# A change to a kernel

A Trainium2 kernel in raw Bass. Each change is traced through the code before it is run; then its result is given, and at the end why.

## The inputs

The reference program's inputs, by name, type and shape:

~~~text
x: float32 [8, 128, 256]
ctx_1024: float32 [8, 128, 128]
g_xattn: float32 [1]
g_ffn: float32 [1]
L0_xattn_Wq: float32 [256, 256]
L0_xattn_bq: float32 [256]
L0_xattn_Wk: float32 [128, 256]
L0_xattn_bk: float32 [256]
L0_xattn_Wv: float32 [128, 256]
L0_xattn_bv: float32 [256]
L0_xattn_Wkv_dca: float32 [128, 512]
L0_xattn_bkv_dca: float32 [512]
L0_xattn_qn_w: float32 [16]
L0_xattn_qn_b: float32 [16]
L0_xattn_kn_w: float32 [16]
L0_xattn_kn_b: float32 [16]
L0_xattn_kn_dca_w: float32 [16]
L0_xattn_kn_dca_b: float32 [16]
L0_xattn_Wo: float32 [256, 256]
L0_xattn_bo: float32 [256]
L0_ffn_W_up: float32 [1024, 256]
L0_ffn_b_up: float32 [1024]
L0_ffn_W_down: float32 [128, 1024]
L0_ffn_b_down: float32 [128]
L0_ffn_W_q: float32 [1024, 128]
L0_ffn_keys: float32 [8, 45, 2, 64]
L0_ffn_down_embed: float32 [2048, 128]
L0_ffn_up_embed: float32 [2048, 256]
~~~

## The kernel

This version passes the check below. Parts that the changes do not touch are left out, as marked.

~~~python
from contextlib import ExitStack
import concourse.bass as bass
from concourse import mybir
def gated_xattn_peer_kernel(
    nc: bass.Bass,
    x: bass.AP,
    x_t: bass.AP,
    y_t: bass.AP,
    gates: bass.AP,
    w_q: bass.AP,
    b_q: bass.AP,
    w_kv: bass.AP,
    b_kv: bass.AP,
    ln_wb: bass.AP,
    w_o: bass.AP,
    b_o: bass.AP,
    w_up_t: bass.AP,
    b_up: bass.AP,
    w_down_t: bass.AP,
    b_down: bass.AP,
    w_ret: bass.AP,
    keys_t: bass.AP,
# ... lines 23 to 26 left out
):
# ... lines 28 to 31 left out
    ALU = mybir.AluOpType
    ACT = mybir.ActivationFunctionType
    X = mybir.AxisListType.X
    P = 128
    B, S, D = x.shape
    DY, KEYS = y_t.shape[1:]
    DCA = 16
    MAIN = KEYS - DCA
    H, HD = 16, D // 16
    G = D // P
    HG = H // G
    DC = w_up_t.shape[1]
    NC = DC // P
    NK = keys_t.shape[2]
    NH, K = 8, 8
    HK = NH * K
    NE = 2048
    EC = NE // P
    PAIRS = P // 2
    QP = 16
    EPS_X, EPS_QK = 1e-5, 1e-6
    SCALE = HD ** -0.5
    ctx = ExitStack()
    with ctx:
        def sb(name, shape, dt=f32):
            return ctx.enter_context(nc.sbuf_tensor(name, shape, dt))
        def ps(name, shape, dt=f32):
            return ctx.enter_context(nc.psum_tensor(name, shape, dt))
        def sem(name):
            return ctx.enter_context(nc.semaphore(name))
# ... lines 62 to 64 left out
        side_mask = sb("side_mask", [P, 2])
# ... lines 66 to 71 left out
        bqkv = sb("bqkv", [P, 3 * D])
# ... lines 73 to 81 left out
        keys_sb = sb("keys_sb", [P, 8, NK])
        simw = sb("simw", [P, 2 * NH * NK])
        down_sb = sb("down_sb", [P, EC, P])
        up_sb = sb("up_sb", [P, EC, D])
        means = sb("means", [P, 6, H])
        area = sb("area", [P, 4 * H * P + B * H * 2 * (HD + 1) + 4 * D])
# ... lines 88 to 90 left out
        def heads_area(i, h):
            return area[:, i * H * P:(i + 1) * H * P].rearrange("p (h c) -> p h c", h=h)
        def mask_area(i, a):
            return area[:, i * PAIRS * P // 2:(i + 1) * PAIRS * P // 2].bitcast(bf16).rearrange("p (a b) -> p a b", a=a)
# ... lines 95 to 98 left out
        SUM = HD
        o = 4 * H * P
        v_ext = area[:, o:o + B * H * 2 * (HD + 1)].rearrange("p (b h s d) -> p b h s d", b=B, h=H, s=2)
        o += B * H * 2 * (HD + 1)
        bv_side = area[:, o:o + 2 * D].rearrange("p (s n) -> p s n", s=2)
        o += 2 * D
        ctx_part = area[:, o:o + 2 * D].rearrange("p (h s d) -> p h s d", h=H, s=2)
        wq_sb = area2[:, 0:512].rearrange("p (g n) -> p g n", g=G)
# ... lines 107 to 113 left out
        wret_sb = area4[:, 0:1024].rearrange("p (c n) -> p c n", n=P)
# ... lines 115 to 177 left out
        bank = [ps(f"bank{i}", [P, 512]) for i in range(4)]
        wide = ps("wide", [P, 2048])
        bank += [wide[:, i * 512:(i + 1) * 512] for i in range(4)]
        bank = [b[:, :] for b in bank]
        made = {}
        def s(name):
            if name not in made:
                made[name] = ctx.enter_context(nc.semaphore(name))
            return made[name]
        def reuse(eng, name, count):
            if not isinstance(count, int) or count > 0:
                eng.wait_ge(s(name), count)
        def wait_apart(eng, name):
            eng.sem_inc(s(name), 1)
        class Chain:
            def __init__(self, eng, name):
                self.eng, self.sem, self.base, self.n = eng, s(name), 0, 0
            def link(self, ins, meanwhile=None):
                self.n += 1
                ins.then_inc(self.sem, 1)
                if meanwhile:
                    meanwhile()
                self.eng.wait_ge(self.sem, self.base + self.n)
        def steps(eng, body, ahead, chain=None, behind=0):
            for t in range(-ahead, 1 + behind):
                n0 = chain.n if chain else 0
                body(t)
            count = chain.n - n0 if chain else 0
            before = chain.base + chain.n if chain else 0
            with eng.Fori(1 + behind, B - ahead) as t:
                if chain:
                    chain.base, chain.n = t * count + (before - (1 + behind) * count), 0
                body(t)
                assert not chain or chain.n == count
            if chain:
                chain.base, chain.n = before + (B - ahead - 1 - behind) * count, 0
            for t in range(B - ahead, B + behind):
                body(t)
        def there(t):
            return not isinstance(t, int) or 0 <= t < B
        sides = ((0, 0, MAIN), (1, MAIN, KEYS))
        z_bank = (5, 6, 3, 4)
        pair_bank = (5, 6, 7, 5)
        block = ctx.enter_context(nc.Block())
        @block.sync
        def _(sp):
            def load_tile(t):
                reuse(sp, "v_ps", t)
                sp.dma_start(x_tile[:, :, :], x_t[bass.ds(t, 1)].rearrange("a p g n -> (a p) g n")).then_inc(s("tile_in"), 16)
                sp.dma_start(y_main[:, 0:MAIN], y_t[bass.ds(t, 1), :, 0:MAIN].rearrange("a p n -> (a p) n")).then_inc(s("tile_in"), 16)
                sp.dma_start(y_dca[:, MAIN:P], y_t[bass.ds(t, 1), :, MAIN:P].rearrange("a p n -> (a p) n")).then_inc(s("tile_in"), 16)
            sp.dma_start(wq_sb[:, :, :], w_q.rearrange("(g p) n -> p g n", p=P)).then_inc(s("wqkv_in"), 16)
            sp.dma_start(wkv_sb[:, :, :], w_kv.rearrange("a p n -> p a n")).then_inc(s("wqkv_in"), 16)
            sp.dma_start(bqkv[:, 0:D], b_q.unsqueeze(0).broadcast_to([P, D])).then_inc(s("wqkv_in"), 16)
            sp.dma_start(bqkv[0:MAIN, D:3 * D], b_kv[0:1, :].broadcast_to([MAIN, 2 * D])).then_inc(s("wqkv_in"), 16)
            sp.dma_start(bqkv[MAIN:P, D:3 * D], b_kv[1:2, :].broadcast_to([DCA, 2 * D])).then_inc(s("wqkv_in"), 16)
            sp.dma_start(x1[:, :, :], x.rearrange("b p n -> p b n")).then_inc(s("x_in"), 16)
            sp.wait_ge(s("y_zero"), 2)
            load_tile(0)
            sp.dma_start(gate_in[:, :], gates.unsqueeze(0).broadcast_to([P, 2])).then_inc(s("gate_in"), 16)
            sp.dma_start(bo_t[:, :], b_o.unsqueeze(0).broadcast_to([P, D])).then_inc(s("gate_in"), 16)
            sp.dma_start(wb[:, :], ln_wb).then_inc(s("wb_in"), 16)
            sp.dma_start(wo_sb[:, :, :], w_o.rearrange("(g p) n -> p g n", p=P)).then_inc(s("wo_in"), 16)
            sp.dma_start(wup_sb[:, :, :], w_up_t.rearrange("(g p) n -> p g n", p=P)).then_inc(s("ffn_in"), 16)
            sp.dma_start(bup_sb[:, :], b_up).then_inc(s("ffn_in"), 16)
            sp.dma_start(wdown_sb[:, :, :], w_down_t.rearrange("(c p) n -> p c n", p=P)).then_inc(s("ffn_in"), 16)
            sp.dma_start(bdown_sb[:, :], b_down).then_inc(s("ffn_in"), 16)
            sp.dma_start(wret_sb[:, :, :], w_ret.rearrange("(c p) n -> p c n", p=P)).then_inc(s("ret_in"), 16)
            sp.dma_start(keys_sb[:, :, :], keys_t).then_inc(s("ret_in"), 16)
            sp.dma_start(down_sb[:, :, :], down_t.rearrange("p (c r) -> p c r", r=P)).then_inc(s("ret_in"), 16)
            sp.dma_start(up_sb[:, :, :], up.rearrange("(c r) n -> r c n", r=P)).then_inc(s("ret_in"), 16)
            with sp.Fori(1, B) as t:
                load_tile(t)
            def spread_lo(t):
                row = lo_scratch[bass.ds(t, 1)]
                sp.wait_ge(s("lo_ready"), t + 1)
                for side in range(2):
                    sp.dma_start(row[:, :, side, :].rearrange("a j k -> (a j) k"),
                                 lo_bf[side * PAIRS:(side + 1) * PAIRS, :]).then_inc(s("lo_stored"), 16)
                sp.wait_ge(s("lo_stored"), (t + 1) * 32)
                reuse(sp, "pick_r_ready", t)
                sp.dma_start(lo_all[:, :, :].rearrange("p a b -> p (a b)"),
                             row.rearrange("a j s k -> a (j s k)").broadcast_to([P, PAIRS * P])).then_inc(s("lo_all_in"), 16)
            def store(t):
                sp.wait_ge(s("y_ready"), t + 1)
                sp.dma_start(out[bass.ds(t, 1)].rearrange("a p n -> (a p) n"), y_out[:, :]).then_inc(s("y_stored"), 16)
            def experts(t):
                if there(t + 2):
                    spread_lo(t + 2)
                if there(t):
                    store(t)
            steps(sp, experts, 2)
            sp.wait_ge(s("y_stored"), 16 * B)
# ... lines 271 to 294 left out
            pool.tensor_tensor(x1[:, :, :], x1[:, :, :], bo_t[:, :].unsqueeze(1).broadcast_to([P, B, D]), ALU.add).then_inc(s("x1_ready"), 1)
# ... lines 296 to 304 left out
            def rstd_x1(t):
                pool.wait_ge(s("var1_ready"), t + 1)
                reuse(pool, "xn1_ready", t)
                pool.tensor_tensor(rstd1[:, :], var1[:, :], minus_half[:, 0:1], ALU.pow).then_inc(s("rstd1_ready"), 1)
            def attention(t):
                if there(t - 1):
                    rstd_x1(t - 1)
                if there(t + 1):
                    diagonals(t + 1)
# ... lines 314 to 317 left out
        def _(act):
# ... lines 319 to 321 left out
            def squares(t):
                act.wait_ge(s("qk_ready"), t + 1)
                reuse(act, "qk_ss_ready", t)
                act.activation(qk_sq[:, :, :], qk[:, :, :], ACT.Square).then_inc(s("qk_sq_ready"), 1)
# ... lines 326 to 347 left out
            def take_ctx(t):
                act.wait_ge(s("ctx_t_ps"), t + 1)
                reuse(act, "attn_ps", t)
                act.activation(ctx_t[:, :, :].rearrange("p g c -> p (g c)"), bank[3][:, 0:D], ACT.Copy).then_inc(s("ctx_t_ready"), 1)
            def take_xn1(t):
                act.wait_ge(s("xn1_t_ps"), t + 1)
                act.activation(xn1_t[:, :, bass.ds(t * P, P)], bank[3][:, 0:D].rearrange("p (g c) -> p g c", c=P),
                               ACT.Copy).then_inc(s("xn1_t_ready"), 1)
            def attention(t):
                if there(t):
                    exps(t)
# ... lines 359 to 362 left out
                if there(t):
                    take_prob(t)
                if there(t - 1):
                    take_xn1(t - 1)
                if there(t):
                    take_ctx(t)
            steps(act, attention, 2, behind=1)
            act.wait_ge(s("ffn_in"), 64)
            act.wait_ge(s("simw_ps"), 2)
            for side in range(2):
                for odd in range(2):
                    act.activation(simw[:, side * NH * NK:(side + 1) * NH * NK].rearrange("p (h o k) -> p h o k", o=2, k=NK)[:, :, odd, :],
                                   bank[3 + side + 2 * odd][:, 0:NH // 2 * NK].rearrange("p (h k) -> p h k", k=NK), ACT.Copy).then_inc(s("simw_ready"), 1)
            def silu_up(t, half):
                reuse(act, "down_ps", t)
                act.wait_ge(s("up_ps"), 2 * t + half + 1)
                for c in range(NC // 2):
                    i = half * NC // 2 + c
                    last = act.activation(h_t[:, i, :], bank[3 + half][:, c * P:(c + 1) * P], ACT.Silu, bias=bup_sb[:, i:i + 1])
                last.then_inc(s("h_t_ready"), 1)
            def take_hp(t):
                act.wait_ge(s("down_ps"), t + 1)
                act.activation(hp_t[:, bass.ds(t * P, P)], bank[2][:, 0:P], ACT.Identity, bias=bdown_sb[:, 0:1]).then_inc(s("hp_ready"), 1)
                reuse(act, "sim_ps", t)
                act.activation(hp[:, :], bank[2][:, 0:P], ACT.Identity, bias=bdown_sb[:, 0:1]).then_inc(s("hp_ready"), 1)
            def part_z(t, part, q):
                left = ("z_ps", "z_rest_ps", "z_low_ps")[part]
                if part == q == 0:
                    reuse(act, "z_sel_ps", 4 * t)
                act.wait_ge(s(left), 4 * t + q + 1)
                act.activation(z_part[:, part, :, 4 * q:4 * q + 4].rearrange("p t c -> p c t"),
                               bank[z_bank[q]].rearrange("p (c t) -> p c t", t=P),
                               ACT.Copy).then_inc(s(("z_top_ready", "z_mid_ready", "z_low_ready")[part]), 1)
            def exp_best(t):
                act.wait_ge(s("bshift_ready"), t + 1)
                reuse(act, "by_token_ready", t)
                act.activation(bexp[:, :, :], bshift[:, :, :], ACT.Exp).then_inc(s("bexp_ready"), 1)
# ... lines 400 to 408 left out
            def tanh_act(t):
                act.wait_ge(s("act_in_ready"), t + 1)
                reuse(act, "wt_hi_ready", t)
                act.activation(act_tanh[:, :], act_in[:, :], ACT.Tanh, scale=0.5).then_inc(s("act_tanh_ready"), 1)
# ... lines 413 to 421 left out
            def numbers(t):
                act.wait_ge(s("part_ready"), t + 1)
                reuse(act, "by_k_ps", t)
                act.activation(by_token[:, 0, :, :], part_u[:, 0:1, :].broadcast_to([P, 2, HK]), ACT.Copy)
                act.activation(by_token[:, 1, 0, :], part_u[:, 1, :], ACT.Copy)
                act.activation(by_token[:, 1, 1, :], part_u[:, 1, :], ACT.Copy, bias=float(EC)).then_inc(s("numbers_ready"), 1)
            def experts(t):
                if there(t + 2):
                    silu_up(t + 2, 0)
                if there(t):
                    tanh_act(t)
                if there(t + 2):
                    silu_up(t + 2, 1)
                if there(t + 1):
                    part_z(t + 1, 0, 0)
                    part_z(t + 1, 0, 1)
                if there(t + 2):
                    take_hp(t + 2)
                if there(t + 1):
                    for part, q in ((1, 0), (1, 1), (0, 2), (2, 0), (2, 1), (0, 3)):
                        part_z(t + 1, part, q)
                    take_by_k(t + 1)
                if there(t):
                    take_wt(t, 0)
                    take_wt(t, 1)
                if there(t + 1):
                    part_z(t + 1, 1, 2)
                    part_z(t + 1, 1, 3)
                if there(t):
                    take_wt(t, 2)
                    take_wt(t, 3)
                if there(t + 1):
                    part_z(t + 1, 2, 2)
                    part_z(t + 1, 2, 3)
                if there(t + 2):
                    exp_best(t + 2)
                    numbers(t + 2)
            steps(act, experts, 2)
        @block.vector
        def _(dve):
            chain = Chain(dve, "dve_step")
            link = chain.link
            dve.wait_ge(s("wqkv_in"), 80)
            tensors = [wq_sb[:, 0, :], wq_sb[:, 1, :], wkv_sb[:, 0, 0:D], wkv_sb[:, 1, 0:D], bqkv[:, 0:D], bqkv[:, D:2 * D]]
            tensors = [a.rearrange("p (h d) -> p h d", d=HD) for a in tensors]
            for i, a in enumerate(tensors):
                last = dve.tensor_reduce(means[:, i, :], a, X, ALU.add)
            link(last)
            link(dve.tensor_scalar(means[:, :, :], means[:, :, :], 1.0 / HD, None, ALU.mult))
            for i, a in enumerate(tensors):
                last = dve.tensor_tensor(a, a, means[:, i, :].unsqueeze(2).broadcast_to([P, H, HD]), ALU.subtract)
            last.then_inc(s("wqk_ready"), 1)
            dve.wait_ge(s("side_mask_ready"), 1)
            for side in range(2):
                dve.tensor_scalar(bv_side[:, side, :], bqkv[:, 2 * D:3 * D], side_mask[:, side:side + 1], None, ALU.mult)
            dve.tensor_copy(v_ext[:, :, :, :, SUM].rearrange("p b h s -> p (b h) s"), side_mask[:, :].unsqueeze(1).broadcast_to([P, B * H, 2]))
            dve.wait_ge(s("mean_ps"), 1)
            for g in range(G):
                last = dve.tensor_tensor(wq_sb[:, g, :], wq_sb[:, g, :], bank[0][:, 0:D], ALU.subtract)
            last.then_inc(s("wq_ready"), 1)
            dve.wait_ge(s("x_in"), 16)
            for t in range(B):
                last = dve.bn_stats(xstat[:, t, :], x1[:, t, :])
            link(last)
            for t in range(B):
                last = dve.bn_aggr(xmv[:, t, :], xstat[:, t, :])
            link(last)
            dve.tensor_scalar(xvar[:, :], xmv[:, :, 1], EPS_X, None, ALU.add).then_inc(s("xvar_ready"), 1)
            dve.wait_ge(s("gate_ready"), 1)
            dve.wait_ge(s("ident_ready"), 1)
            dve.tensor_scalar(minus_ident[:, :], ident[:, :], -1.0, None, ALU.mult).then_inc(s("minus_ident_ready"), 1)
            dve.tensor_scalar(half_gate[:, :], gate[:, 1:2], 0.5, None, ALU.mult)
            dve.tensor_scalar(bo_t[:, :], bo_t[:, :], gate[:, 0:1], None, ALU.mult).then_inc(s("bo_ready"), 1)
            def bias_qkv(t):
                dve.wait_ge(s("qk_ps"), t + 1)
# ... lines 497 to 518 left out
            def norm_qk(t):
                reuse(dve, "qk_t_ps", t)
                dve.tensor_tensor(qkn[:, :, :], qk[:, :, :], root[:, :].unsqueeze(2).broadcast_to([P, 2 * H, HD]),
                                  ALU.mult).then_inc(s("qkn_ready"), 1)
# ... lines 523 to 535 left out
            def take_context(t):
                pv = [bank[1 + g][:, 0:HG * 2 * (HD + 1)].rearrange("p (h s d) -> p h s d", h=HG, s=2) for g in range(G)]
                for g in range(G):
                    dve.wait_ge(s("pv_ps"), G * t + g + 1)
                    last = dve.reciprocal(rsum[:, g * HG:(g + 1) * HG, :], pv[g][:, :, :, SUM])
                link(last)
                for g in range(G):
                    hs = slice(g * HG, (g + 1) * HG)
                    reuse(dve, "ctx_ready", t)
                    last = dve.tensor_tensor(ctx_part[:, hs, :, :], pv[g][:, :, :, 0:HD],
                                             rsum[:, hs, :].unsqueeze(3).broadcast_to([P, HG, 2, HD]), ALU.mult)
                last.then_inc(s("pv_read"), 1)
                dve.wait_ge(s("pv_read"), t + 1)
                reuse(dve, "ctx_t_ps", t)
                dve.tensor_tensor(ctx_sb[:, :].rearrange("p (h d) -> p h d", d=HD), ctx_part[:, :, 0, :], ctx_part[:, :, 1, :],
                                  ALU.add).then_inc(s("ctx_ready"), 1)
            def residual(t):
                row = x1[:, bass.ds(t, 1), :]
                dve.wait_ge(s("attn_ps"), t + 1)
                dve.scalar_tensor_tensor(row, bank[0][:, 0:D].unsqueeze(1), gate[:, 0:1], row, ALU.mult, ALU.add).then_inc(s("x1_done"), 1)
                dve.wait_ge(s("x1_done"), t + 1)
                wait_apart(dve, "dve_passed")
                link(dve.bn_stats(stat1[:, :], row.rearrange("p a n -> p (a n)")))
                wait_apart(dve, "dve_passed")
                link(dve.bn_aggr(mv1[:, :], stat1[:, :]))
                reuse(dve, "rstd1_ready", t)
                dve.tensor_scalar(var1[:, :], mv1[:, 1:2], EPS_X, None, ALU.add).then_inc(s("var1_ready"), 1)
            def norm_x1(t):
                dve.wait_ge(s("rstd1_ready"), t + 1)
                reuse(dve, "xn1_t_ps", t)
                dve.tensor_scalar(xn1[:, :].unsqueeze(1), x1[:, bass.ds(t, 1), :], mv1[:, 0:1], rstd1[:, :], ALU.subtract, ALU.mult).then_inc(s("xn1_ready"), 1)
            def attention(t):
                if there(t):
                    softmax_shift(t)
# ... lines 570 to 575 left out
                if there(t + 2):
                    var_qk(t + 2)
                    norm_qk(t + 2)
                if there(t):
                    take_context(t)
            dve.wait_ge(s("xrstd_ready"), 1)
            dve.wait_ge(s("x1_ready"), 1)
            steps(dve, attention, 2, chain, behind=1)
            def top_keys(t):
                dve.wait_ge(s("sim_ps"), t + 1)
                wait_apart(dve, "dve_passed")
                sims = [bank[side][:, h * NK:(h + 1) * NK] for side in range(2) for h in range(NH)]
                for i, sim in enumerate(sims):
                    last = dve.max(top_v[:, i, :], sim)
                link(last)
                wait_apart(dve, "dve_passed")
                for i, sim in enumerate(sims):
                    last = dve.max_index(top_i[:, i, :], top_v[:, i, :], sim)
                last.then_inc(s("top_ready"), 1)
                dve.tensor_tensor(sums[:, :, :, :], top_v[:, 0:NH, :].unsqueeze(3).broadcast_to([P, NH, K, K]),
                                  top_v[:, NH:2 * NH, :].unsqueeze(2).broadcast_to([P, NH, K, K]), ALU.add)
                dve.wait_ge(s("top_ready"), t + 1)
                link(dve.tensor_copy(top_f[:, :, :], top_i[:, :, :].rearrange("p g a -> p a g")))
                wait_apart(dve, "dve_passed")
            def top_experts(t):
                for h in range(NH):
                    last = dve.max(best[:, h, :], sums[:, h, :, :].rearrange("p a b -> p (a b)"))
                link(last)
                dve.tensor_tensor(bshift[:, :, :], best[:, :, :], best[:, :, 0:1].broadcast_to([P, NH, K]), ALU.subtract).then_inc(s("bshift_ready"), 1)
                for h in range(NH):
                    last = dve.max_index(pick[:, h, :], best[:, h, :], sums[:, h, :, :].rearrange("p a b -> p (a b)"))
                link(last)
                flat = pick[:, :, :].rearrange("p h k -> p (h k)")
                dve.tensor_scalar(pick2[:, 0, :], flat, 3, None, ALU.logical_shift_right)
                link(dve.tensor_scalar(pick2[:, 1, :], flat, K - 1, None, ALU.bitwise_and))
                link(dve.tensor_copy(pick2f[:, :].rearrange("p (k s h) -> p k s h", s=2, h=NH), pick2[:, :, :].rearrange("p s (h k) -> p k s h", k=K)))
                link(dve.tensor_tensor(one_hot[:, :, :], iota8[:, :, :], pick2f[:, :].unsqueeze(1).broadcast_to([P, K, 2 * HK]), ALU.is_equal))
                def sum_exps():
                    dve.wait_ge(s("bexp_ready"), t + 1)
                    dve.tensor_reduce(bsum[:, :], bexp[:, :, :], X, ALU.add)
                def invert_sums():
                    dve.reciprocal(brec[:, :], bsum[:, :])
                def probabilities():
                    reuse(dve, "by_k_ps", t)
                    for side in range(2):
                        last = dve.tensor_tensor(by_token[:, 2, side, :].rearrange("p (h k) -> p h k", k=K), bexp[:, :, :],
                                                 brec[:, :].unsqueeze(2).broadcast_to([P, NH, K]), ALU.mult)
                    last.then_inc(s("by_token_ready"), 1)
                link(dve.tensor_tensor(chosen[:, :, :].rearrange("p a (k g) -> p a k g", k=K), one_hot[:, :, :].rearrange("p a (k g) -> p a k g", k=K),
                                       top_f[:, :, :].unsqueeze(2).broadcast_to([P, K, K, 2 * NH]), ALU.mult))
                sum_exps()
                link(dve.tensor_reduce(side_i[:, :, :, :].rearrange("p k s h -> p (k s h)"), chosen[:, :, :].rearrange("p a x -> p x a"), X, ALU.add))
                invert_sums()
                link(dve.scalar_tensor_tensor(expert_u[:, :].rearrange("p (h k) -> p k h", k=K), side_i[:, :, 0, :], float(NK), side_i[:, :, 1, :],
                                              ALU.mult, ALU.add))
                reuse(dve, "numbers_ready", t)
                dve.tensor_scalar(part_u[:, 0, :], expert_u[:, :], P - 1, None, ALU.bitwise_and)
                dve.tensor_scalar(part_u[:, 1, :], expert_u[:, :], 7, None, ALU.logical_shift_right).then_inc(s("part_ready"), 1)
                probabilities()
                dve.wait_ge(s("part_ready"), t + 1)
                reuse(dve, "lo_stored", 32 * t)
                dve.tensor_copy(lo_bf[:, :], part_u[:, 0, :]).then_inc(s("lo_ready"), 1)
            def mask_rows(t):
                dve.wait_ge(s("lo_all_in"), 16 * (t + 1))
                reuse(dve, "z_sel_ps", 4 * t)
                dve.tensor_scalar(pick_r[:, :, :], lo_all[:, :, :], iota_p[:, 0:1], None, ALU.is_equal).then_inc(s("pick_r_ready"), 1)
            def mask_hi(t):
                dve.wait_ge(s("by_k_ready"), 4 * (t + 1))
                reuse(dve, "wt_hi_ready", t)
                dve.tensor_tensor(pick_hi[:, :, :], lo_hi_k[:, 1:2, :].broadcast_to([P, 2 * EC, PAIRS]), iota_hi[:, :, :],
                                  ALU.is_equal).then_inc(s("pick_hi_ready"), 1)
            def mask_k(t, quarter):
                rows = slice(quarter * P // 4, (quarter + 1) * P // 4)
                reuse(dve, "wt_e_ps", 4 * t)
                last = dve.tensor_tensor(pick_k[:, rows, :], lo_hi_k[:, 0:1, :].broadcast_to([P, P // 4, PAIRS]), iota_lo[:, rows, :], ALU.is_equal)
                if quarter == 3:
                    last.then_inc(s("pick_k_ready"), 1)
            def select_z(t):
                dve.wait_ge(s("pick_hi_ready"), t + 1)
                for q in range(4):
                    dve.wait_ge(s("z_sel_ps"), 4 * t + q + 1)
                    for side in range(2):
                        rows = slice(side * PAIRS, (side + 1) * PAIRS)
                        last = dve.tensor_tensor(z_sel[rows, q * QP:(q + 1) * QP, :],
                                                 bank[pair_bank[q]].rearrange("p (j s c) -> p j s c", s=2, c=EC)[rows, :, side, :],
                                                 pick_hi[rows, side * EC:(side + 1) * EC, q * QP:(q + 1) * QP].rearrange("p c j -> p j c"), ALU.mult)
                    last.then_inc(s("z_sel_read"), 1)
                dve.wait_ge(s("z_sel_read"), 4 * (t + 1))
                link(dve.tensor_reduce(z_k[:, :], z_sel[:, :, :], X, ALU.add))
                dve.tensor_tensor(act_in[:, :], z_k[:, :], prob_k[:, :], ALU.mult).then_inc(s("act_in_ready"), 1)
            def weights(t, meanwhile):
                meanwhile(0)
                dve.wait_ge(s("act_tanh_ready"), t + 1)
                link(dve.scalar_tensor_tensor(wt[:, :], act_tanh[:, :], 1.0, act_in[:, :], ALU.add, ALU.mult), lambda: meanwhile(1))
                link(dve.tensor_copy(wt_part[:, 0, :], wt[:, :]))
                link(dve.tensor_tensor(wt_rest[:, :], wt[:, :], wt_part[:, 0, :], ALU.subtract), lambda: meanwhile(2))
                link(dve.tensor_copy(wt_part[:, 1, :], wt_rest[:, :]))
                reuse(dve, "wt_e_ps", 4 * t)
                link(dve.tensor_tensor(wt_part[:, 2, :], wt_rest[:, :], wt_part[:, 1, :], ALU.subtract), lambda: meanwhile(3))
                for part in range(3):
                    last = dve.tensor_tensor(wt_hi[:, part, :, :], pick_hi[:, :, :],
                                             wt_part[:, part:part + 1, :].broadcast_to([P, 2 * EC, PAIRS]), ALU.mult)
                last.then_inc(s("wt_hi_ready"), 1)
            def finish(t):
                dve.wait_ge(s("out_ps"), t + 1)
                reuse(dve, "y_stored", 16 * t)
                dve.scalar_tensor_tensor(y_out[:, :].unsqueeze(1), bank[2][:, 0:D].unsqueeze(1), half_gate[:, 0:1], x1[:, bass.ds(t, 1), :],
                                         ALU.mult, ALU.add).then_inc(s("y_ready"), 1)
            def experts(t):
                if there(t):
                    select_z(t)
                    weights(t, lambda i: mask_k(t, i))
                if there(t + 1):
                    mask_rows(t + 1)
                    mask_hi(t + 1)
                if there(t + 2):
                    top_keys(t + 2)
                    top_experts(t + 2)
                if there(t):
                    finish(t)
            dve.wait_ge(s("iota_ready"), 1)
            steps(dve, experts, 2, chain)
        @block.tensor
        def _(pe):
            mm = pe.matmul
            def transpose(to, what):
                return pe.transpose(to, what, ident[:, :])
            def qkv(t):
# ... lines 704 to 708 left out
                for i, (to, done) in enumerate(((bank[1][:, D:2 * D], "qk_ps"), (bank[2][:, 0:D], "v_ps"))):
                    cols = slice(i * D, (i + 1) * D)
                    mm(to, y_main[:, :], wkv_sb[:, 0, cols], start=True, stop=False)
                    mm(to, y_dca[:, :], wkv_sb[:, 1, cols], start=False, stop=True).then_inc(s(done), 1)
            def turn_qk(t):
                flat = qkn[:, :, :].rearrange("p h d -> p (h d)")
                pe.wait_ge(s("qkn_ready"), t + 1)
                reuse(pe, "ctx_t_ready", t - 1)
                reuse(pe, "k_t_ready", 2 * t)
                for i in range(2 * G):
                    last = transpose(bank[3][:, i * P:(i + 1) * P], flat[:, i * P:(i + 1) * P])
                last.then_inc(s("qk_t_ps"), 1)
            def scores(t):
                pe.wait_ge(s("q_t_ready"), t + 1)
                for g in range(G):
                    pe.wait_ge(s("k_diag_ready"), G * t + g + 1)
                    reuse(pe, "prob_t_ready", G * t + (g + 1 - G))
                    for half in range(2):
                        last = mm(bank[4 + 2 * g + half], q_t[:, g, :],
                                  k_diag[:, g, half * HG // 2:(half + 1) * HG // 2, :].rearrange("p h c -> p (h c)"), start=True, stop=True)
                    last.then_inc(s("scores_ready"), 1)
# ... lines 730 to 735 left out
            def context(t):
                pe.wait_ge(s("v_ready"), min(t + 3, B) if isinstance(t, int) else t + 3)
                for g in range(G):
                    pe.wait_ge(s("prob_t_ready"), G * t + g + 1)
# ... lines 740 to 743 left out
            def turn_ctx(t):
                pe.wait_ge(s("ctx_ready"), t + 1)
                pe.wait_ge(s("k_t_ready"), 2 * min(t + 2, B) if isinstance(t, int) else 2 * (t + 2))
                reuse(pe, "xn1_t_ready", t)
                for g in range(G):
                    last = transpose(bank[3][:, g * P:(g + 1) * P], ctx_sb[:, g * P:(g + 1) * P])
                last.then_inc(s("ctx_t_ps"), 1)
            def project(t):
                pe.wait_ge(s("ctx_t_ready"), t + 1)
                reuse(pe, "x1_done", t)
                for g in range(G):
                    last = mm(bank[0][:, 0:D], ctx_t[:, g, :], wo_sb[:, g, :], start=g == 0, stop=g == G - 1)
                last.then_inc(s("attn_ps"), 1)
            def turn_xn1(t):
                pe.wait_ge(s("xn1_ready"), t + 1)
                pe.wait_ge(s("k_t_ready"), 2 * min(t + 3, B) if isinstance(t, int) else 2 * (t + 3))
                pe.wait_ge(s("ctx_t_ready"), t + 1)
                for g in range(G):
                    last = transpose(bank[3][:, g * P:(g + 1) * P], xn1[:, g * P:(g + 1) * P])
                last.then_inc(s("xn1_t_ps"), 1)
            def attention(t):
                if there(t + 2):
                    qkv(t + 2)
# ... lines 767 to 779 left out
            pe.wait_ge(s("ident_ready"), 1)
            pe.wait_ge(s("wqk_ready"), 1)
            pe.wait_ge(s("mean_w_ready"), 1)
            for g in range(G):
                last = mm(bank[0][:, 0:D], mean_w[:, :], wq_sb[:, g, :], start=g == 0, stop=g == G - 1)
            last.then_inc(s("mean_ps"), 1)
            pe.wait_ge(s("wq_ready"), 1)
            pe.wait_ge(s("wo_in"), 16)
            steps(pe, attention, 2, behind=1)
            pe.wait_ge(s("ret_in"), 64)
            pe.wait_ge(s("xn1_t_ready"), B)
            for i in range(2 * NH):
                rows = slice(i % 2 * (P // 2), (i % 2 + 1) * (P // 2))
                h = i % NH // 2
                last = mm(bank[3 + i // NH + i % 2 * 2][:, h * NK:(h + 1) * NK], wret_sb[rows, i // 2, :], keys_sb[rows, i // 2, :], start=True, stop=True)
                if i >= 2 * NH - 2:
                    last.then_inc(s("simw_ps"), 1)
            pe.wait_ge(s("ffn_in"), 64)
            pe.wait_ge(s("simw_ready"), 4)
            pe.wait_ge(s("minus_ident_ready"), 1)
            def layer_up(t):
                reuse(pe, "z_low_ready", 4 * (t - 1))
                for half in range(2):
                    for c in range(NC // 2):
                        i = half * NC // 2 + c
                        for d in range(G):
                            last = mm(bank[3 + half][:, c * P:(c + 1) * P], wup_sb[:, d, i * P:(i + 1) * P], xn1_t[:, d, bass.ds(t * P, P)],
                                      start=d == 0, stop=d == G - 1)
                    last.then_inc(s("up_ps"), 1)
            def layer_down(t):
                pe.wait_ge(s("h_t_ready"), 2 * (t + 1))
                reuse(pe, "by_k_ready", 4 * (t - 1))
                reuse(pe, "y_ready", t - 2)
                for c in range(NC):
                    last = mm(bank[2][:, 0:P], wdown_sb[:, c, :], h_t[:, c, :], start=c == 0, stop=c == NC - 1)
                last.then_inc(s("down_ps"), 1)
            def similarities(t):
                pe.wait_ge(s("hp_ready"), 2 * (t + 1))
                reuse(pe, "top_ready", t)
                for side in range(2):
                    last = mm(bank[side][:, 0:NH * NK], hp[:, :], simw[:, side * NH * NK:(side + 1) * NH * NK], start=True, stop=True)
                last.then_inc(s("sim_ps"), 1)
            def inner(t, q):
                if q == 0:
                    reuse(pe, "z_sel_read", 4 * t)
# ... lines 825 to 832 left out
            def take_off(t, part, q):
                pe.wait_ge(s(("z_top_ready", "z_mid_ready")[part]), 4 * t + q + 1)
                mm(bank[z_bank[q]].rearrange("p (c t) -> p c t", t=P), minus_ident[:, :], z_part[:, part, :, 4 * q:4 * q + 4].rearrange("p t c -> p c t"),
                   start=False, stop=True, skip_group_check=True).then_inc(s(("z_rest_ps", "z_low_ps")[part]), 1)
# ... lines 837 to 844 left out
            def gather(t):
                pe.wait_ge(s("pick_r_ready"), t + 1)
                pe.wait_ge(s("z_low_ready"), 4 * (t + 1))
                reuse(pe, "wt_e_ready", 8 * t)
                for q in range(4):
                    if q == 3:
                        pe.wait_ge(s("z_sel_read"), 4 * t + 1)
                    for j in range(QP):
                        pair = q * QP + j
                        for part in range(3):
                            last = mm(bank[pair_bank[q]][:, j * 2 * EC:(j + 1) * 2 * EC].rearrange("p (s c) -> p s c", c=EC), pick_r[:, pair, :],
                                      z_part[:, part, :, :].rearrange("p (s j) c -> p s j c", s=2)[:, :, pair, :], start=part == 0, stop=part == 2)
                    last.then_inc(s("z_sel_ps"), 1)
# ... lines 858 to 867 left out
                    for part in range(3):
                        last = mm(bank[pair_bank[q]][:, j * 2 * EC:(j + 1) * 2 * EC], pick_k[:, :, pair], wt_hi[:, part, :, pair],
                                  start=part == 0, stop=part == 2)
                last.then_inc(s("wt_e_ps"), 1)
            def combine(t):
                pe.wait_ge(s("wt_e_ready"), 8 * (t + 1))
                pe.wait_ge(s("by_k_ready"), 4 * min(t + 2, B) if isinstance(t, int) else 4 * (t + 2))
                for c in range(EC):
                    last = mm(bank[2][:, 0:D], wt_e[:, c, :], up_sb[:, c, :], start=c == 0, stop=c == EC - 1)
                last.then_inc(s("out_ps"), 1)
            def experts(t):
                if there(t + 2):
                    layer_up(t + 2)
                if there(t + 1):
                    inner(t + 1, 0)
                    inner(t + 1, 1)
                if there(t + 2):
                    layer_down(t + 2)
                if there(t + 1):
                    take_off(t + 1, 0, 0)
                    take_off(t + 1, 0, 1)
                    inner(t + 1, 2)
                if there(t + 2):
                    similarities(t + 2)
                if there(t + 1):
                    take_off(t + 1, 1, 0)
                    take_off(t + 1, 1, 1)
                    inner(t + 1, 3)
                    turn_by_token(t + 1)
                if there(t):
                    scatter(t, 0)
                    scatter(t, 1)
                if there(t + 1):
                    take_off(t + 1, 0, 2)
                    take_off(t + 1, 0, 3)
                if there(t):
                    scatter(t, 2)
                    scatter(t, 3)
                if there(t + 1):
                    take_off(t + 1, 1, 2)
                    take_off(t + 1, 1, 3)
                if there(t):
                    combine(t)
                if there(t + 1):
                    gather(t + 1)
            steps(pe, experts, 2)
def kernel(**inputs):
    import numpy as np
    import concourse.bacc as bacc
    from concourse import mybir as _mybir
    from concourse.bass_utils import run_bass_kernel_spmd
    a = {k.removeprefix("L0_"): np.asarray(v) for k, v in inputs.items()}
    D, H, HD, P, DCA = 256, 16, 16, 128, 16
    def heads_apart(w):
        return w.reshape(*w.shape[:-1], H, 2, HD).swapaxes(-3, -2).reshape(*w.shape[:-1], 2 * D)
    xn = [a["xattn_qn_w"], a["xattn_qn_b"], a["xattn_kn_w"], a["xattn_kn_b"], a["xattn_kn_dca_w"], a["xattn_kn_dca_b"]]
    keys = a["ffn_keys"].transpose(2, 0, 3, 1)
    keys = keys.reshape(8, P, keys.shape[3]).transpose(1, 0, 2)
    laid = {
        "x": a["x"],
        "x_t": a["x"].reshape(8, P, D // P, P).transpose(0, 3, 2, 1),
        "y_t": a["ctx_1024"].swapaxes(1, 2),
        "gates": np.concatenate([a["g_xattn"], a["g_ffn"]]),
        "w_q": a["xattn_Wq"],
        "b_q": a["xattn_bq"],
        "w_kv": np.stack([heads_apart(np.concatenate([a["xattn_Wk"], a["xattn_Wv"]], 1)), a["xattn_Wkv_dca"]]),
        "b_kv": np.stack([heads_apart(np.concatenate([a["xattn_bk"], a["xattn_bv"]])), a["xattn_bkv_dca"]]),
        "ln_wb": np.stack([np.tile(v, P // HD) for v in xn], 1),
        "w_o": a["xattn_Wo"],
        "b_o": a["xattn_bo"],
        "w_up_t": a["ffn_W_up"].T,
        "b_up": a["ffn_b_up"].reshape(-1, P).T,
        "w_down_t": a["ffn_W_down"].T,
        "b_down": a["ffn_b_down"].reshape(P, 1),
        "w_ret": a["ffn_W_q"],
        "keys_t": keys,
        "down_t": a["ffn_down_embed"].T,
        "up": a["ffn_up_embed"],
    }
    nc = bacc.Bacc("TRN2", target_bir_lowering=False, num_devices=1)
    arrays, args = {}, []
    for name, v in laid.items():
        v = np.ascontiguousarray(v)
        arrays[name] = v
        args.append(nc.dram_tensor(name, v.shape, _mybir.dt.from_np(v.dtype), kind="ExternalInput").ap())
    scratch = nc.dram_tensor("lo_scratch", (8, 64, 2, 64), _mybir.dt.bfloat16, kind="Internal").ap()
    out = nc.dram_tensor("out", (8, P, D), _mybir.dt.float32, kind="ExternalOutput").ap()
    gated_xattn_peer_kernel(nc, *args, scratch, out)
    r = run_bass_kernel_spmd(nc, [arrays], core_ids=[0])
    return r.results[0]["out"]
~~~

## The check

Each version is built for the chip and then run in the instruction-level simulator with its race detector on. The run must end, and the outputs must be finite and agree with the reference within bounds. A version can fail by a data race, a semaphore race, a deadlock, NaN or inf, wrong values, a read of memory that it has not written, or a refusal by the build. The simulator fills memory that was never written with NaN and refuses most reads of bytes that still belong to an earlier tile.

## Change 1, to the kernel above

~~~diff
--- before.py
+++ after.py
@@ -198,21 +198,27 @@
                 if meanwhile:
                     meanwhile()
                 self.eng.wait_ge(self.sem, self.base + self.n)
-        def steps(eng, body, ahead, chain=None, behind=0):
-            for t in range(-ahead, 1 + behind):
+        def steps(eng, body, ahead, chain=None, behind=0, first=None, before={}):
+            def step(t):
+                if t in before:
+                    before[t]()
                 n0 = chain.n if chain else 0
                 body(t)
-            count = chain.n - n0 if chain else 0
-            before = chain.base + chain.n if chain else 0
+                return chain.n - n0 if chain else 0
+            for t in range(-ahead if first is None else first, 1 + behind):
+                count = step(t)
+            done = chain.base + chain.n if chain else 0
             with eng.Fori(1 + behind, B - ahead) as t:
                 if chain:
-                    chain.base, chain.n = t * count + (before - (1 + behind) * count), 0
+                    chain.base, chain.n = t * count + (done - (1 + behind) * count), 0
                 body(t)
                 assert not chain or chain.n == count
             if chain:
-                chain.base, chain.n = before + (B - ahead - 1 - behind) * count, 0
+                chain.base, chain.n = done + (B - ahead - 1 - behind) * count, 0
             for t in range(B - ahead, B + behind):
-                body(t)
+                step(t)
+        def at(t, *which):
+            return isinstance(t, int) and t in which
         def there(t):
             return not isinstance(t, int) or 0 <= t < B
         sides = ((0, 0, MAIN), (1, MAIN, KEYS))
@@ -237,16 +243,20 @@
             sp.dma_start(gate_in[:, :], gates.unsqueeze(0).broadcast_to([P, 2])).then_inc(s("gate_in"), 16)
             sp.dma_start(bo_t[:, :], b_o.unsqueeze(0).broadcast_to([P, D])).then_inc(s("gate_in"), 16)
             sp.dma_start(wb[:, :], ln_wb).then_inc(s("wb_in"), 16)
+            sp.dma_start(wret_sb[:, :, :], w_ret.rearrange("(c p) n -> p c n", p=P)).then_inc(s("ret_in"), 16)
+            sp.dma_start(keys_sb[:, :, :], keys_t).then_inc(s("ret_in"), 16)
+            load_tile(1)
             sp.dma_start(wo_sb[:, :, :], w_o.rearrange("(g p) n -> p g n", p=P)).then_inc(s("wo_in"), 16)
+            load_tile(2)
             sp.dma_start(wup_sb[:, :, :], w_up_t.rearrange("(g p) n -> p g n", p=P)).then_inc(s("ffn_in"), 16)
             sp.dma_start(bup_sb[:, :], b_up).then_inc(s("ffn_in"), 16)
             sp.dma_start(wdown_sb[:, :, :], w_down_t.rearrange("(c p) n -> p c n", p=P)).then_inc(s("ffn_in"), 16)
             sp.dma_start(bdown_sb[:, :], b_down).then_inc(s("ffn_in"), 16)
-            sp.dma_start(wret_sb[:, :, :], w_ret.rearrange("(c p) n -> p c n", p=P)).then_inc(s("ret_in"), 16)
-            sp.dma_start(keys_sb[:, :, :], keys_t).then_inc(s("ret_in"), 16)
-            sp.dma_start(down_sb[:, :, :], down_t.rearrange("p (c r) -> p c r", r=P)).then_inc(s("ret_in"), 16)
-            sp.dma_start(up_sb[:, :, :], up.rearrange("(c r) n -> r c n", r=P)).then_inc(s("ret_in"), 16)
-            with sp.Fori(1, B) as t:
+            load_tile(3)
+            sp.dma_start(down_sb[:, :, :], down_t.rearrange("p (c r) -> p c r", r=P)).then_inc(s("experts_in"), 16)
+            load_tile(4)
+            sp.dma_start(up_sb[:, :, :], up.rearrange("(c r) n -> r c n", r=P)).then_inc(s("experts_in"), 16)
+            with sp.Fori(5, B) as t:
                 load_tile(t)
             def spread_lo(t):
                 row = lo_scratch[bass.ds(t, 1)]
@@ -366,14 +376,15 @@
                     take_xn1(t - 1)
                 if there(t):
                     take_ctx(t)
-            steps(act, attention, 2, behind=1)
-            act.wait_ge(s("ffn_in"), 64)
-            act.wait_ge(s("simw_ps"), 2)
-            for side in range(2):
-                for odd in range(2):
-                    act.activation(simw[:, side * NH * NK:(side + 1) * NH * NK].rearrange("p (h o k) -> p h o k", o=2, k=NK)[:, :, odd, :],
-                                   bank[3 + side + 2 * odd][:, 0:NH // 2 * NK].rearrange("p (h k) -> p h k", k=NK), ACT.Copy).then_inc(s("simw_ready"), 1)
+            def take_simw():
+                act.wait_ge(s("simw_ps"), 2)
+                for side in range(2):
+                    for odd in range(2):
+                        act.activation(simw[:, side * NH * NK:(side + 1) * NH * NK].rearrange("p (h o k) -> p h o k", o=2, k=NK)[:, :, odd, :],
+                                       bank[3 + side + 2 * odd][:, 0:NH // 2 * NK].rearrange("p (h k) -> p h k", k=NK), ACT.Copy).then_inc(s("simw_ready"), 1)
             def silu_up(t, half):
+                if half == 0 and at(t, 0):
+                    act.wait_ge(s("ffn_in"), 64)
                 reuse(act, "down_ps", t)
                 act.wait_ge(s("up_ps"), 2 * t + half + 1)
                 for c in range(NC // 2):
@@ -437,6 +448,9 @@
                     part_z(t + 1, 0, 1)
                 if there(t + 2):
                     take_hp(t + 2)
+                if at(t, -1):
+                    exp_best(0)
+                    numbers(0)
                 if there(t + 1):
                     for part, q in ((1, 0), (1, 1), (0, 2), (2, 0), (2, 1), (0, 3)):
                         part_z(t + 1, part, q)
@@ -453,10 +467,11 @@
                 if there(t + 1):
                     part_z(t + 1, 2, 2)
                     part_z(t + 1, 2, 3)
-                if there(t + 2):
+                if there(t + 2) and not at(t, -2):
                     exp_best(t + 2)
                     numbers(t + 2)
-            steps(act, experts, 2)
+            steps(act, attention, 2, behind=1, before={-1: take_simw, B: lambda: experts(-2)})
+            steps(act, experts, 2, first=-1)
         @block.vector
         def _(dve):
             chain = Chain(dve, "dve_step")
@@ -471,14 +486,6 @@
             for i, a in enumerate(tensors):
                 last = dve.tensor_tensor(a, a, means[:, i, :].unsqueeze(2).broadcast_to([P, H, HD]), ALU.subtract)
             last.then_inc(s("wqk_ready"), 1)
-            dve.wait_ge(s("side_mask_ready"), 1)
-            for side in range(2):
-                dve.tensor_scalar(bv_side[:, side, :], bqkv[:, 2 * D:3 * D], side_mask[:, side:side + 1], None, ALU.mult)
-            dve.tensor_copy(v_ext[:, :, :, :, SUM].rearrange("p b h s -> p (b h) s"), side_mask[:, :].unsqueeze(1).broadcast_to([P, B * H, 2]))
-            dve.wait_ge(s("mean_ps"), 1)
-            for g in range(G):
-                last = dve.tensor_tensor(wq_sb[:, g, :], wq_sb[:, g, :], bank[0][:, 0:D], ALU.subtract)
-            last.then_inc(s("wq_ready"), 1)
             dve.wait_ge(s("x_in"), 16)
             for t in range(B):
                 last = dve.bn_stats(xstat[:, t, :], x1[:, t, :])
@@ -487,6 +494,14 @@
                 last = dve.bn_aggr(xmv[:, t, :], xstat[:, t, :])
             link(last)
             dve.tensor_scalar(xvar[:, :], xmv[:, :, 1], EPS_X, None, ALU.add).then_inc(s("xvar_ready"), 1)
+            dve.wait_ge(s("mean_ps"), 1)
+            for g in range(G):
+                last = dve.tensor_tensor(wq_sb[:, g, :], wq_sb[:, g, :], bank[0][:, 0:D], ALU.subtract)
+            last.then_inc(s("wq_ready"), 1)
+            dve.wait_ge(s("side_mask_ready"), 1)
+            for side in range(2):
+                dve.tensor_scalar(bv_side[:, side, :], bqkv[:, 2 * D:3 * D], side_mask[:, side:side + 1], None, ALU.mult)
+            dve.tensor_copy(v_ext[:, :, :, :, SUM].rearrange("p b h s -> p (b h) s"), side_mask[:, :].unsqueeze(1).broadcast_to([P, B * H, 2]))
             dve.wait_ge(s("gate_ready"), 1)
             dve.wait_ge(s("ident_ready"), 1)
             dve.tensor_scalar(minus_ident[:, :], ident[:, :], -1.0, None, ALU.mult).then_inc(s("minus_ident_ready"), 1)
@@ -551,6 +566,8 @@
                                   ALU.add).then_inc(s("ctx_ready"), 1)
             def residual(t):
                 row = x1[:, bass.ds(t, 1), :]
+                if at(t, 0):
+                    dve.wait_ge(s("x1_ready"), 1)
                 dve.wait_ge(s("attn_ps"), t + 1)
                 dve.scalar_tensor_tensor(row, bank[0][:, 0:D].unsqueeze(1), gate[:, 0:1], row, ALU.mult, ALU.add).then_inc(s("x1_done"), 1)
                 dve.wait_ge(s("x1_done"), t + 1)
@@ -579,7 +596,6 @@
                 if there(t):
                     take_context(t)
             dve.wait_ge(s("xrstd_ready"), 1)
-            dve.wait_ge(s("x1_ready"), 1)
             steps(dve, attention, 2, chain, behind=1)
             def top_keys(t):
                 dve.wait_ge(s("sim_ps"), t + 1)
@@ -685,14 +701,20 @@
                 if there(t):
                     select_z(t)
                     weights(t, lambda i: mask_k(t, i))
-                if there(t + 1):
+                if there(t + 1) and not at(t, -1):
                     mask_rows(t + 1)
                     mask_hi(t + 1)
                 if there(t + 2):
                     top_keys(t + 2)
                     top_experts(t + 2)
-                if there(t):
+                if at(t, -1):
+                    mask_rows(0)
+                    mask_hi(0)
+                if at(t, B - 1):
+                    finish(t - 1)
+                if there(t) and not at(t, B - 2):
                     finish(t)
+            dve.wait_ge(s("xn1_t_ps"), B)
             dve.wait_ge(s("iota_ready"), 1)
             steps(dve, experts, 2, chain)
         @block.tensor
@@ -749,6 +771,8 @@
                     last = transpose(bank[3][:, g * P:(g + 1) * P], ctx_sb[:, g * P:(g + 1) * P])
                 last.then_inc(s("ctx_t_ps"), 1)
             def project(t):
+                if at(t, 0):
+                    pe.wait_ge(s("wo_in"), 16)
                 pe.wait_ge(s("ctx_t_ready"), t + 1)
                 reuse(pe, "x1_done", t)
                 for g in range(G):
@@ -783,21 +807,18 @@
             for g in range(G):
                 last = mm(bank[0][:, 0:D], mean_w[:, :], wq_sb[:, g, :], start=g == 0, stop=g == G - 1)
             last.then_inc(s("mean_ps"), 1)
-            pe.wait_ge(s("wq_ready"), 1)
-            pe.wait_ge(s("wo_in"), 16)
-            steps(pe, attention, 2, behind=1)
-            pe.wait_ge(s("ret_in"), 64)
-            pe.wait_ge(s("xn1_t_ready"), B)
-            for i in range(2 * NH):
-                rows = slice(i % 2 * (P // 2), (i % 2 + 1) * (P // 2))
-                h = i % NH // 2
-                last = mm(bank[3 + i // NH + i % 2 * 2][:, h * NK:(h + 1) * NK], wret_sb[rows, i // 2, :], keys_sb[rows, i // 2, :], start=True, stop=True)
-                if i >= 2 * NH - 2:
-                    last.then_inc(s("simw_ps"), 1)
-            pe.wait_ge(s("ffn_in"), 64)
-            pe.wait_ge(s("simw_ready"), 4)
-            pe.wait_ge(s("minus_ident_ready"), 1)
+            def fold_keys():
+                pe.wait_ge(s("ret_in"), 32)
+                for i in range(2 * NH):
+                    rows = slice(i % 2 * (P // 2), (i % 2 + 1) * (P // 2))
+                    h = i % NH // 2
+                    last = mm(bank[3 + i // NH + i % 2 * 2][:, h * NK:(h + 1) * NK], wret_sb[rows, i // 2, :], keys_sb[rows, i // 2, :], start=True, stop=True)
+                    if i >= 2 * NH - 2:
+                        last.then_inc(s("simw_ps"), 1)
             def layer_up(t):
+                if at(t, 0):
+                    pe.wait_ge(s("ffn_in"), 64)
+                    pe.wait_ge(s("xn1_t_ready"), 1)
                 reuse(pe, "z_low_ready", 4 * (t - 1))
                 for half in range(2):
                     for c in range(NC // 2):
@@ -815,6 +836,8 @@
                 last.then_inc(s("down_ps"), 1)
             def similarities(t):
                 pe.wait_ge(s("hp_ready"), 2 * (t + 1))
+                if at(t, 0):
+                    pe.wait_ge(s("simw_ready"), 4)
                 reuse(pe, "top_ready", t)
                 for side in range(2):
                     last = mm(bank[side][:, 0:NH * NK], hp[:, :], simw[:, side * NH * NK:(side + 1) * NH * NK], start=True, stop=True)
@@ -871,6 +894,7 @@
                 last.then_inc(s("wt_e_ps"), 1)
             def combine(t):
                 pe.wait_ge(s("wt_e_ready"), 8 * (t + 1))
+                reuse(pe, "y_ready", t)
                 pe.wait_ge(s("by_k_ready"), 4 * min(t + 2, B) if isinstance(t, int) else 4 * (t + 2))
                 for c in range(EC):
                     last = mm(bank[2][:, 0:D], wt_e[:, c, :], up_sb[:, c, :], start=c == 0, stop=c == EC - 1)
@@ -906,11 +930,18 @@
                 if there(t + 1):
                     take_off(t + 1, 1, 2)
                     take_off(t + 1, 1, 3)
-                if there(t):
+                if there(t) and there(t + 2):
                     combine(t)
                 if there(t + 1):
                     gather(t + 1)
-            steps(pe, experts, 2)
+                if there(t) and not there(t + 2):
+                    combine(t)
+            pe.wait_ge(s("wq_ready"), 1)
+            steps(pe, attention, 2, behind=1, before={-1: fold_keys, B: lambda: experts(-2)})
+            pe.wait_ge(s("experts_in"), 32)
+            pe.wait_ge(s("xn1_t_ready"), B)
+            pe.wait_ge(s("minus_ident_ready"), 1)
+            steps(pe, experts, 2, first=-1)
 def kernel(**inputs):
     import numpy as np
     import concourse.bacc as bacc
~~~

### Trace

1. Hunks in diff order.
- `steps` gains `first`, `before` and inner `step`; `before` renamed `done`; new `at`.
- SP: `w_ret`, `keys` loads move ahead of `load_tile(1)`; tiles 1 to 4 are interleaved with weights; `experts_in` is a new semaphore for `down_sb` and `up_sb`; `Fori(5, B)`.
- ACT: `take_simw` becomes a function run before attention step -1, reading banks 3, 4, 5, 6; `ffn_in` wait moves to `silu_up`; `exp_best(0)`, `numbers(0)` move to experts step -1; experts(-2) runs before attention step B.
- DVE: prologue reordered; `x1_ready` wait moves to `residual`; `mask_rows(0)`, `mask_hi(0)` later; `finish(6)` deferred; new wait `xn1_t_ps` B.
- PE: `wo_in`, `ffn_in`, `simw_ready` waits move; `fold_keys` runs before attention step -1, writing banks 3 to 6; experts(-2) runs before attention step B; `combine` gains a `y_ready` reuse and a new place.

2. `steps` arithmetic. With `ahead=2, behind=1`, attention runs t = -2..1, Fori 2..5, then 6, 7, 8. `before` keys -1 and 8 both fall on unrolled steps, so both hooks run. For experts, `first=-1` gives -1, 0, Fori 1..5, 6, 7. On DVE the default start -2 stays, and `count` comes from step 0, which has all parts and no `at` branch that alters links. The counts agree.

3. SP order: can it deadlock? `load_tile(1)` waits for `v_ps` 1, from `qkv(0)` in PE step -2, whose inputs are tile 0 and the first loads. `wo_in` follows; its consumer is `project(0)`. `load_tile(2)` waits for `v_ps` 2, from step -1. PE there first runs `fold_keys`, waiting for `ret_in` 32, and those two loads were issued before `load_tile(1)`. `load_tile(3)` needs `qkv(2)` in step 0 and `load_tile(4)` needs `qkv(3)` in step 1; each only needs loads issued earlier. No cycle appears here. `ret_in` has exactly two DMAs, 32 in all, and `experts_in` two, 32 in all, so both waits demand full landing.

4. DVE prologue. `wq_sb` minus `bank[0]` still waits for `mean_ps`, and `wq_ready` is still awaited on PE before attention. The `x1` statistics read raw `x`, behind `x_in` 16. `side_mask_ready` still precedes `bv_side` and `v_ext`. The first `residual` waits for `x1_ready`, ahead of its read of `x1`. These close at their printed waits.

5. `fold_keys` on PE. For i in 0..15 the bank is `3 + i // NH + i % 2 * 2`: i = 0..7 gives 3 and 5, i = 8..15 gives 4 and 6. Its only wait is `pe.wait_ge(s("ret_in"), 32)`. ACT's `take_simw` waits for `simw_ps` 2 and reads the four banks, incrementing `simw_ready` four times. The two `simw_ps` increments are on the last matmuls (i = 14 and 15), and the Trainium skill's TensorE page has matmuls finish in program order, so these reads come after all writes. Operands are legal: stationary and moving share the same partition half.

6. Who next writes bank 3 on PE? `turn_qk` transposes into `bank[3][:, i * P:(i + 1) * P]` for i = 0..3, columns 0 to 511. Its printed waits are `qkn_ready` t + 1, `reuse(pe, "ctx_t_ready", t - 1)` and `reuse(pe, "k_t_ready", 2 * t)`. For t = 0 the last two are counts -1 and 0, which `reuse` skips. For t = 1 they are 0 (skipped) and 2. In the old code `take_simw` ran after attention, with PE then waiting for `simw_ready` 4 before `layer_up`. Now that wait sits only in `similarities(0)`, far after.

7. Which step issues `turn_qk(0)`? The lines of PE `attention` that place it are left out. Pool runs `diagonals(t + 1)` in step t, and its `k_t_ready` use suggests step t issues `turn_qk(t + 1)`; `turn_qk(t + 2)` is the other fit. Both are tested.

8. Case A: `turn_qk(0)` in step -1, after `fold_keys`. It needs `qkn_ready` 1, from DVE `norm_qk(0)` in DVE step -2. That follows `squares(0)`, in ACT step -2 on the same pattern, so before `take_simw`. Nothing in that path implies ACT has read bank 3. The order is: PE writes folded keys into bank 3, ACT reads them, PE transposes over them, with no `simw_ready` wait between the last two. That leaves a read and a write of the same bytes unordered.

9. Case B: `turn_qk(0)` in step -2. Then `fold_keys` writes bank 3 with no `k_t_ready` 2 wait, so the reader of the transposes of tile 0 is unprotected. Either placement leaves a race on bank 3. The Trainium skill's PSUM page also says a TensorE write with a ScalarE read in one bank and quadrant at the same time is a collision, whatever the columns.

10. Could an unseen line order it? `turn_qk`, `fold_keys` and `take_simw` are printed whole. Only the omitted part of `qkv`, `attention` or a neighbour could carry a wait, and code that predates the fold's new place would have had no cause to name `simw_ready`, which appears only at the printed places.

11. Attention step 8. Before it PE runs experts(-2): `layer_up(0)` writes banks 3 and 4. `project(7)`, taken as issued in step 7, waited for `ctx_t_ready` 8, so `take_ctx(7)` has left bank 3, and `turn_ctx(7)` waited for `xn1_t_ready` 7. `turn_xn1(7)` later writes bank 3, after `layer_down(0)` waited for `h_t_ready` 2, so `silu_up(0)` is finished. Bank 3 is covered here.

12. Bank 0 at that place. `similarities(0)` writes `bank[0]` and `bank[1]` after `hp_ready` 2, `simw_ready` 4 and a skipped `top_ready`. `residual(7)` on DVE reads `bank[0][:, 0:D]` and signals `x1_done` 8. Formerly `turn_xn1(7)` with `xn1_ready` 8 and the `xn1_t_ready` B wait preceded `similarities(0)`. Now neither does: `layer_up(0)` waits only for `xn1_t_ready` 1. ACT's `silu_up(0)` and `take_hp(0)` do not depend on DVE's residual of tile 7. If `project(7)` is in step 7, this is a second unordered pair. Were it in step 8, it would overwrite the similarities instead.

13. Remaining places. DVE's `top_keys(0)` comes after `xn1_t_ps` 8 and `sim_ps` 1. DVE waits for `bexp_ready` 1 inside experts(-2), while ACT produces it in experts(-1) after `take_hp(1)`; PE supplies `down_ps` 2 without needing DVE's tile-0 masks, so no cycle. `finish(6)` in step 7: `combine(7)` waits for `y_ready` 7, and DVE runs `finish(6)` after `weights(7)`, which needs no `out_ps` 8. This also closes.

14. Weighing. The bank 3 fault comes earliest, in attention step -1, and holds for either hidden placement; the bank 0 fault comes later. Both are missing orders rather than lost counts, so the race detector is expected to stop the run on a PSUM access of PE against ACT.

Verdict before the run: it fails with a data race (chance of passing: 7 in 100).

### Result

The version failed with a data race.

~~~text
RaceCondition: Single-core race (core 0)
READ(area) without proper synchronization with prior op WRITE(area) which is DVE instruction #33, but this READ is only synchronized with DVE instructions through #32.
Prior Instruction I-788 : DVE TensorScalarPtr wait:S[side_mask_ready]>=1 out=[dt.float32@area_set+12544:[[13568, 128], [1, 256]]] in=[dt.float32@bqkv_set+512:[[768, 128], [1, 256]], dt.float32@side_mask_set:[[2, 128], [1, 1]]] op0=AluOpType.mult reverse0=False op1=AluOpType.bypass reverse1=False apply_transpose=False is_tensor_scalar_addr=False is_scalar_tensor_tensor=False is_tensor_tensor_scan=False negate_second_output=False 
Current Instruction I-801 : DVE TensorScalarPtr wait:S[v_ps]>=1 out=[dt.float32@area_set+8192:[[13568, 128], [34, 16], [1, 16]]] in=[dt.float32@bank2_set:[[512, 128], [1, 256]], dt.float32@side_mask_set:[[2, 128], [1, 1]], dt.float32@area_set+12544:[[13568, 128], [1, 256]]] op0=AluOpType.mult reverse0=False op1=AluOpType.add reverse1=False apply_transpose=False is_tensor_scalar_addr=False is_scalar_tensor_tensor=True is_tensor_tensor_scan=False negate_second_output=False 
~~~

## Trying a fix

Step 4 clears this place wrongly. I-788, the write of `bv_side`, is DVE instruction #33; I-801, likely in `bias_qkv(0)`, reads it after a wait for `v_ps` 1, which orders DVE only through #32. Before the change, two `link(last)` waits of the statistics followed that write. Now it follows both; `wq_ready`, which PE passes on through `v_ps`, sits on the subtraction just ahead. Program order is no wait, so DVE must wait for its own writes: a link on the `v_ext` copy covers them all. The same lack of a wait shows in bank 3 after `fold_keys` (steps 6 and 8) and bank 0 in `similarities(0)` (step 12). PE waits for `simw_ready`; tile 0's similarities move behind `xn1_t_ready` B, safe wherever `project(7)` stands, and `layer_up(0)` waits for `take_ctx(7)`.

~~~diff
--- before.py
+++ after.py
@@ -502,5 +502,5 @@
             for side in range(2):
                 dve.tensor_scalar(bv_side[:, side, :], bqkv[:, 2 * D:3 * D], side_mask[:, side:side + 1], None, ALU.mult)
-            dve.tensor_copy(v_ext[:, :, :, :, SUM].rearrange("p b h s -> p (b h) s"), side_mask[:, :].unsqueeze(1).broadcast_to([P, B * H, 2]))
+            link(dve.tensor_copy(v_ext[:, :, :, :, SUM].rearrange("p b h s -> p (b h) s"), side_mask[:, :].unsqueeze(1).broadcast_to([P, B * H, 2])))
             dve.wait_ge(s("gate_ready"), 1)
             dve.wait_ge(s("ident_ready"), 1)
@@ -816,8 +816,10 @@
                     if i >= 2 * NH - 2:
                         last.then_inc(s("simw_ps"), 1)
+                pe.wait_ge(s("simw_ready"), 4)
             def layer_up(t):
                 if at(t, 0):
                     pe.wait_ge(s("ffn_in"), 64)
                     pe.wait_ge(s("xn1_t_ready"), 1)
+                    pe.wait_ge(s("ctx_t_ready"), B)
                 reuse(pe, "z_low_ready", 4 * (t - 1))
                 for half in range(2):
@@ -912,5 +914,5 @@
                     take_off(t + 1, 0, 1)
                     inner(t + 1, 2)
-                if there(t + 2):
+                if there(t + 2) and not at(t, -2):
                     similarities(t + 2)
                 if there(t + 1):
@@ -941,4 +943,5 @@
             pe.wait_ge(s("experts_in"), 32)
             pe.wait_ge(s("xn1_t_ready"), B)
+            similarities(0)
             pe.wait_ge(s("minus_ident_ready"), 1)
             steps(pe, experts, 2, first=-1)
~~~

The link adds one chain count before `steps` takes its base, so loop counts still agree. ACT reaches `take_simw` after step -2 without needing later PE work, and `take_ctx(7)` precedes experts(-2), so the new PE waits should be met. DVE asks for `sim_ps` only after attention, so the moved similarities close no cycle. The main risk is an overlay or bank use in left-out lines, where experts(-2) or the early fold may still meet an unordered access. Chance of passing: 66 in 100.

The patched version passed the check.

The run confirms that the patched version passes; it was not run on a chip. The link cures the reported fault. The other hunks order more than that fault needs: they guess at left-out placement, and no run tested them alone. PE now stalls after `fold_keys` until `take_simw` is done, and `similarities(0)` leaves experts(-2), so part of both planned overlaps is given up. The `simw_ready` wait in `similarities` is now redundant.

## Why change 1 failed

The rule comes from the message: a DVE read needs proper synchronization with the DVE write of the same bytes, a wait or an explicit drain. Before the change `wq_ready` also came after `bv_side`, and the `x1_ready` wait ahead of attention likely covered the write through `bo_ready` and Pool, whose own wait is left out.

On a chip the Trainium skill's VectorE page measured stale same-engine reads, but says one intervening DVE op removes them. The side 1 op, the `v_ext` copy and five more stand between, so by that page likely only the checker objects; not run.

The trace in hindsight. Right outcome, wrong cause: the trace blamed PE against ACT on `bank[3]`, while the message names DVE against DVE on `area`.

Step 4 decided the miss. "These close at their printed waits" is false for `bv_side`: `side_mask_ready` orders its input, and no printed wait orders its write before the later read.

Step 14's "The bank 3 fault comes earliest" is false: the reported read waits for `v_ps` 1, from `qkv(0)` in PE step -2, before `fold_keys`.

Steps 7 to 9 and 12 rested on left-out placement. The patched version passed with no new wait ahead of `fold_keys`, so the unguarded overwrite of tile 0's transposes that step 9 gives for case B is not in it. The runs settle no more than that: the patch orders the read of `take_simw` and bank 0, and no version was run with the link alone.

To carry over. When a prologue is reordered or a wait moved later, list for each DVE write that DVE reads later the increment, its own or a later one, and the wait that covered it, and check that such a wait still lies before its first DVE reader.
